# A change to a kernel

A Trainium2 kernel in raw Bass. Each change is traced through the code before it is run; then its result is given, and at the end why.

## The inputs

From the reference program:

~~~python
kernel_name = 'mk_macaron_d4_jaxref_r8_2a4abe'
~~~

The reference program's inputs, by name, type and shape:

~~~text
L0_attn_w: float32 [16, 256, 128]
L0_attn_Wq: float32 [128, 128]
L0_attn_Wk: float32 [128, 128]
L0_attn_Wv: float32 [128, 128]
L0_attn_Wr: float32 [128, 128]
L0_attn_u_bias: float32 [16, 8]
L0_attn_v_bias: float32 [16, 8]
L0_ffn_bn_gamma: float32 [128]
L0_ffn_bn_beta: float32 [128]
L0_ffn_w_q: float32 [2048, 128]
L0_ffn_keys_p: float32 [8, 32, 2, 128]
L0_ffn_down: float32 [8192, 128]
L0_ffn_up: float32 [8192, 128]
L1_attn_W_qkv: float32 [384, 128]
L1_attn_W_o: float32 [128, 128]
L1_ffn_wqkv: float32 [2, 128, 1536]
L1_ffn_q_scale: float32 [2, 64]
L1_ffn_k_scale: float32 [2, 64]
L1_ffn_wo: float32 [2, 512, 128]
L1_ffn_ln_g: float32 [2, 128]
L1_ffn_ln_b: float32 [2, 128]
L1_ffn_w1: float32 [2, 128, 682]
L1_ffn_b1: float32 [2, 682]
L1_ffn_w2: float32 [2, 341, 128]
L1_ffn_b2: float32 [2, 128]
L2_attn_W_q: float32 [128, 128]
L2_attn_W_k: float32 [128, 128]
L2_attn_W_v: float32 [128, 128]
L2_attn_b_q: float32 [128]
L2_attn_b_k: float32 [128]
L2_attn_b_v: float32 [128]
L2_ffn_router_w: float32 [128, 64]
L2_ffn_gate_w: float32 [64, 128, 64]
L2_ffn_up_w: float32 [64, 128, 64]
L2_ffn_down_w: float32 [64, 64, 128]
L2_ffn_shared_gate_w: float32 [128, 64]
L2_ffn_shared_up_w: float32 [128, 64]
L2_ffn_shared_down_w: float32 [64, 128]
L3_attn_latent_queries: float32 [1, 64, 16, 8]
L3_attn_W_k: float32 [128, 128]
L3_attn_W_v: float32 [128, 128]
L3_attn_W_g: float32 [1024, 128]
L3_attn_W_p: float32 [128, 128]
L3_ffn_w_gate: int32 [384, 128]
L3_ffn_w_up: int32 [384, 128]
L3_ffn_w_down: int32 [128, 384]
~~~

## The kernel

This version passes the check below. Parts that the changes do not touch are left out, as marked.

~~~python
from contextlib import ExitStack
import numpy as np
import concourse.bass as bass
from concourse import mybir
F32 = mybir.dt.float32
I32 = mybir.dt.int32
U32 = mybir.dt.uint32
ALU = mybir.AluOpType
ACT = mybir.ActivationFunctionType
AX = mybir.AxisListType.X
ds = bass.ds
P = 128
D = 128
NB = 16
L = 256
# ... lines 16 to 18 left out
BLK = 512
# ... lines 20 to 40 left out
def constants():
# ... lines 42 to 67 left out
    half = np.arange(0, 64, 2, dtype=f)
    inv = (1.0 / 10000.0 ** (half / f(64))).astype(f).astype(np.float64)
    base = ((half + 0.4 * 64) / (1.4 * 64)).astype(np.float64)
# ... lines 71 to 158 left out
def layer_norm(nc, tag, X, XN, ones_mean, eps, learned=None):
    with Phase(nc, tag) as ph:
# ... lines 161 to 163 left out
        at = [slice(s * BLK, (s + 1) * BLK) for s in range(NBLK)]
# ... lines 165 to 170 left out
        with nc.Block() as block:
# ... lines 172 to 212 left out
            def _(act):
# ... lines 214 to 216 left out
                for half in range(2):
                    part = range(half * NBLK // 2, (half + 1) * NBLK // 2)
# ... lines 219 to 229 left out
def full_attention(nc, tag, R, XN, A, W, ident):
    scale = D ** -0.5
    with Phase(nc, tag) as ph:
        xs = ph.sb("xs", [P, L])
        qT, kT = ph.sb("qT", [P, L]), ph.sb("kT", [P, L])
        V = ph.sb("V", [P, 2, D])
        S, E = ph.sb("S", [P, 2, L]), ph.sb("E", [P, 2, L])
        ET = ph.sb("ET", [P, 2, 2, P])
# ... lines 238 to 243 left out
        OT = ph.ps("OT", [P, 2, 512])
        names = ("loaded cleared staged projected v_made v_copied qk_ready scored shifted exped summed shared turned "
                 "turned_copied valued trip_done passed").split()
        sm = {n: ph.sem(n) for n in names}
        with nc.Block() as block:
# ... lines 249 to 258 left out
            def _(pe):
                pe.wait_ge(sm["loaded"], 64)
                with pe.Fori(0, NB) as b:
# ... lines 262 to 277 left out
                    for t in range(2):
                        pe.wait_ge(sm["turned_copied"], 2 * b + t + 1)
                        for c in range(2):
                            o = pe.matmul(OT[:, t, 0:P], V[:, c, :], ET[:, t, c, :], start=c == 0, stop=c == 1)
                        o.then_inc(sm["valued"], 1)
            @block.scalar
            def _(act):
                act.wait_ge(sm["loaded"], 64)
                with act.Fori(0, NB) as b:
# ... lines 287 to 291 left out
                    act.activation(V[:, :, :], VP[:, 0:L].rearrange("p (t c) -> p t c", t=2), ACT.Copy).then_inc(sm["v_copied"], 1)
# ... lines 293 to 296 left out
                    for t in range(2):
                        act.wait_ge(sm["turned"], 2 * b + t + 1)
                        act.activation(ET[:, t, :, :], TU[:, t, 0:L].rearrange("p (c q) -> p c q", c=2),
                                       ACT.Copy).then_inc(sm["turned_copied"], 1)
            @block.vector
            def _(dve):
# ... lines 303 to 305 left out
                with dve.Fori(0, NB) as b:
# ... lines 307 to 319 left out
                    dve.wait_ge(sm["valued"], 2 * b + 2)
                    at = R[:, seq].rearrange("p (t q) -> p t q", t=2)
                    dve.scalar_tensor_tensor(at, OT[:, :, 0:P], bias[:, 2:3], at, ALU.add, ALU.add).then_inc(sm["trip_done"], 1)
PART_OF_Q = (0, 0, 1, 0, 2, 1, 1, 2)
PART_OF_K = (0, 1, 0, 2, 0, 1, 2, 1)
def strip_attention(nc, tag, kind, R, XN, A, W, ident, shifted=None):
    rel = kind == "rel"
    NH, HD, G, WIN = 16, 8, 8, 384
    NW = 3 if rel else 2
    BF = mybir.dt.bfloat16
    scale = HD ** -0.5
    BEGIN, TAIL, PAIRS = G - 1, G - 1, NB * G
    NT = 1 if rel else 2
    blocks = [(0, 0), (1, 0), (0, 1), (1, 1)] if rel else [(0, 0), (1, 0), (1, 1)]
    keys = (lambda t: L) if rel else (lambda t: P * (t + 1))
    with Phase(nc, tag) as ph:
        xs = ph.sb("xs", [P, L])
        wq, wk, wv = (ph.sb(n, [P, P]) for n in ("wq", "wk", "wv"))
        spread = ph.sb("spread", [P, 2, 3, G, 2, 8, 8], BF)
        whole, rest1, rest2 = (ph.sb(n, [P, NW, L]) for n in ("whole", "rest1", "rest2"))
        part = ph.sb("part", [P, 2, 3, NW, L], BF)
        strips = ph.sb("strips", [P, G, NW, L + 2], BF)
        S, E = ph.sb("S", [P, 2, 2, 2, L]), ph.sb("E", [P, 2, 2, 2, L])
        least = ph.sb("least", [P, 2, 2, 2])
        ET = ph.sb("ET", [P, 2, 4, len(blocks), P])
        V = ph.sb("V", [P, 2, 2, NH, 32])
# ... lines 346 to 349 left out
        OT = ph.ps("OT", [P, 2, L])
        PJ, EX = ph.ps("PJ", [P, 512]), ph.ps("EX", [P, 512])
        if rel:
# ... lines 353 to 355 left out
            RP = ph.sb("RP", [P, G, 2 * L], BF)
# ... lines 357 to 364 left out
        names = ("loaded cleared prepared staged projected prepped crossed parts_made split spread_qk spread_v strips_qk "
                 "strips_v x_made x_kept scored shifted exped turned et_copied valued ot_kept backed recips normed o_turned o_copied "
                 "final added v_made v_copied rp_made rp_kept rp_split rp_spread rp_ready passed").split()
        sm = {n: ph.sem(n) for n in names}
        written = [[ph.sem(f"written{i}{t}") for t in range(2)] for i in range(2)] if rel else None
        landed = [[ph.sem(f"landed{i}{t}") for t in range(2)] for i in range(4)] if rel else None
        loads = 16 * (7 if rel else 8)
        def until(eng, sem, value):
            if not isinstance(value, int) or value > 0:
                eng.wait_ge(sem, value)
# ... lines 375 to 386 left out
        with nc.Block() as block:
            @block.sync
            def _(sp):
# ... lines 390 to 392 left out
                if not rel:
# ... lines 394 to 428 left out
            def _(pool):
                pool.memset(spread[:, :, :, :, :, :, :].rearrange("p w k g r c d -> p (w k g r c d)"), 0.0).then_inc(sm["prepared"], 1)
                pool.memset(strips[:, :, :, :], 0.0).then_inc(sm["cleared"], 1)
                pool.memset(V[:, :, :, :, :], 0.0).then_inc(sm["cleared"], 1)
                pool.wait_ge(sm["cleared"], 2)
                pool.memset(V[:, :, :, :, HD:HD + 1], 1.0).then_inc(sm["cleared"], 1)
                pool.wait_ge(sm["prepared"], 1)
                for w, parts_of in enumerate((PART_OF_Q, PART_OF_K)):
                    for c in range(8):
                        o = pool.tensor_copy(spread[:, w, parts_of[c], :, :, c, :],
                                             ident[:, :].rearrange("p (g r d) -> p g r d", g=G, r=2))
# ... lines 440 to 455 left out
                def split(n, par):
                    if not rel:
# ... lines 458 to 460 left out
                    if not isinstance(n, int) or n > 1:
                        pool.wait_ge(sm["spread_qk"], G * (n - 1))
                        if rel:
                            pool.wait_ge(sm["spread_v"], G * (n - 1))
# ... lines 465 to 467 left out
                if rel:
                    pool.wait_ge(sm["rp_kept"], 1)
                    pool.sem_inc(sm["passed"], 1)
                    two = (lambda x: x[:, 0:2, :].rearrange("p w n -> p (w n)"))
                    in_parts(sm["rp_split"], two(whole), (two(rest1), two(rest2)), [rpart[:, k, :] for k in range(3)], 0)
                    pool.wait_ge(sm["rp_split"], 5)
                stage(0)
                split(0, 0)
                stage(1)
                split(1, 1)
                with pool.Fori(0, NB // 2 - 1) as i:
                    for s in range(2):
                        stage(2 * i + s + 2)
                        split(2 * i + s + 2, s)
            @block.tensor
            def _(pe):
                pe.wait_ge(sm["loaded"], loads)
                pe.wait_ge(sm["prepared"], 2)
                pe.wait_ge(sm["cleared"], 3)
                if rel:
                    pe.matmul(EX[:, :], wr[:, :], emb[:, :], start=True, stop=True).then_inc(sm["rp_made"], 1)
                    pe.wait_ge(sm["rp_split"], 5)
                    for g in range(G):
                        if g >= 2:
                            pe.wait_ge(sm["rp_ready"], g - 1)
                        for n in range(3):
                            o = pe.matmul(XP[:, g % 2, :], spread[:, 1, n, g, :, :, :], rpart[:, n, :], start=n == 0, stop=n == 2)
                        o.then_inc(sm["rp_spread"], 1)
                    pe.wait_ge(sm["rp_ready"], G)
                def distance_rows(b, j, t):
                    if not rel or not exists(b, j):
                        return
                    p = 16 * b + j
                    if t == 0:
                        until(pe, sm["strips_v"], p + 1)
                    until(pe, sm["x_kept"], 2 * p + t)
                    g, own = j % G, P * (t + 1)
                    for at, first, n, row in ((0, 2 * L - own, own, t * P), (own, 0, WIN - own, t * P + 1)):
                        for h in range(2):
                            rows = slice(64 * h, 64 * h + 64)
                            o = pe.matmul(XP[:, h, at:at + n], strips[rows, g, 2, row:row + P], RP[rows, g, first:first + n],
                                          start=True, stop=True)
                    o.then_inc(sm["x_made"], 1)
                def scores(b, j):
                    if not exists(b, j):
                        return
                    p, g = 16 * b + j, j % G
                    until(pe, sm["strips_qk"], p + 1)
                    until(pe, sm["shifted"], 4 * p)
                    for t in range(2):
                        for h in range(2):
                            rows = slice(64 * h, 64 * h + 64)
                            o = pe.matmul(SC[:, h, t, 0:keys(t)], strips[rows, g, 0, t * P:(t + 1) * P],
                                          strips[rows, g, 1, 0:keys(t)], start=True, stop=True)
                    o.then_inc(sm["scored"], 1)
                def turn(b, j, h):
                    if not exists(b, j):
                        return
                    p = 16 * b + j
                    until(pe, sm["exped"], 4 * p + 2 * h + 2)
                    until(pe, sm["et_copied"], 2 * p + h + 1 - NT)
                    for i, (t, c) in enumerate(blocks):
                        o = pe.transpose(TU[:, h % NT, i, :], E[:, j % 2, h, t, c * P:(c + 1) * P], ident[:, :])
                    o.then_inc(sm["turned"], 1)
                def spread_out(b, j, which):
                    if not exists(b, j):
                        return
                    p, g, n = 16 * b + j, j % G, 2 * b + j // G
                    if which == "qk":
                        until(pe, sm["strips_v" if rel else "strips_qk"], p)
                        until(pe, sm["split"], 5 * n + 5)
                        for w in range(2):
                            for k in range(3):
                                o = pe.matmul(PJ[:, w * L:(w + 1) * L], spread[:, w, k, g, :, :, :], part[:, j // G % 2, k, w, :],
                                              start=k == 0, stop=k == 2)
                        o.then_inc(sm["spread_qk"], 1)
                    elif rel:
                        until(pe, sm["strips_qk"], p + 1)
                        for k in range(3):
                            o = pe.matmul(PJ[:, 0:L], spread[:, 0, k, g, :, :, :], part[:, j // G % 2, k, 2, :],
                                          start=k == 0, stop=k == 2)
                        o.then_inc(sm["spread_v"], 1)
                def values(b, j):
# ... lines 551 to 567 stand in the diff
                        o = pe.transpose(EX[:, q * P:(q + 1) * P], OTs[:, q, t * P:(t + 1) * P], ident[:, :])
                    o.then_inc(sm["backed"], 1)
                def project(n, left, right):
                    pe.matmul(EX[:, 0:L], left[:, :], xs[:, :], start=True, stop=True)
                    return pe.matmul(EX[:, L:2 * L], right[:, :], xs[:, :], start=True, stop=True)
                def make_values(n):
                    for t in range(2):
                        o = pe.matmul(EX[:, t * P:(t + 1) * P], xs[:, t * P:(t + 1) * P], wv[:, :], start=True, stop=True)
                    o.then_inc(sm["v_made"], 1)
                def turn_out(n):
                    for t in range(2):
                        o = pe.transpose(EX[:, t * P:(t + 1) * P], O[:, t, :, :], ident[:, :])
                    return o
                def extras(b, j):
                    g, n = j % G, 2 * b + j // G
                    if g == 7 and inside(b, n + 2):
                        until(pe, sm["staged"], n + 3)
                        until(pe, sm["v_copied"], n + 2)
                        project(n + 2, wq, wk).then_inc(sm["projected"], 1)
                    if g == 0 and inside(b, n + 1) and not rel:
                        until(pe, sm["parts_made"], 2 * n + 3)
                        project(n + 1, wqx, wkx).then_inc(sm["crossed"], 1)
                    if g in (2, 3) and inside(b, n - 1):
                        if g == 2:
                            until(pe, sm["ot_kept"], 2 * n)
                            if inside(b, n + 1):
                                until(pe, sm["prepped" if rel else "parts_made"], n + 2 if rel else 2 * n + 4)
                        until(pe, sm["normed"], 2 * n - 4 + g)
                        turn_back(n - 1, g - 2)
                    if g == 4 and inside(b, n - 1):
                        until(pe, sm["normed"], 2 * n)
                        turn_out(n - 1).then_inc(sm["final" if rel else "o_turned"], 1)
                    if g == 5 and inside(b, n - 1) and not rel:
                        until(pe, sm["o_copied"], n)
                        pe.matmul(EX[:, 0:L], wo[:, :], oT[:, :], start=True, stop=True).then_inc(sm["final"], 1)
                    if g == 6 and inside(b, n + 1):
                        until(pe, sm["prepped" if rel else "parts_made"], n + 2 if rel else 2 * n + 4)
                        until(pe, sm["added"], n + 1)
                        make_values(n + 1)
                def rel_step(b, j):
                    distance_rows(b, j + 3, 0)
# ... lines 609 to 616 stand in the diff
                    extras(b, j)
# ... lines 618 to 625 stand in the diff
                steps(pe, rel_step if rel else rope_step)
            @block.scalar
            def _(act):
                if rel:
                    for g in range(1, G, 2):
                        act.wait_ge(sm["rp_spread"], g + 1)
                        act.wait_ge(sm["rp_ready"], g)
                        act.activation(RP[:, g, :], XP[:, 1, :], ACT.Copy).then_inc(sm["rp_ready"], 1)
                def keep_rows(b, j, t):
                    if not rel or not exists(b, j):
                        return
                    until(act, sm["x_made"], 2 * (16 * b + j) + t + 1)
                    until(act, written[j % 2][t], 16 * (8 * b + j // 2))
# ... lines 639 to 645 stand in the diff
                    if exists(b, j):
                        until(act, sm["spread_qk"], 16 * b + j + 1)
                        act.activation(strips[:, j % G, 0:2, 0:L], PJ[:, :].rearrange("p (w n) -> p w n", w=2),
                                       ACT.Copy).then_inc(sm["strips_qk"], 1)
                def raise_up(b, j, h):
                    if not exists(b, j):
                        return
                    p = 16 * b + j
                    until(act, sm["turned"], 2 * (p - 1))
                    for t in range(2):
                        until(act, sm["shifted"], 4 * p + 2 * h + t + 1)
                        act.activation(E[:, j % 2, h, t, 0:keys(t)], S[:, j % 2, h, t, 0:keys(t)], ACT.Exp,
# ... lines 658 to 675 stand in the diff
                steps(act, step)
            @block.vector
            def _(dve):
                dve.sem_inc(sm["added"], 1)
                dve.wait_ge(sm["loaded"], loads)
                if rel:
                    dve.wait_ge(sm["rp_made"], 1)
                    dve.tensor_copy(whole[:, 0:2, :], EX[:, :].rearrange("p (w n) -> p w n", w=2)).then_inc(sm["rp_kept"], 1)
                    for g in range(0, G, 2):
                        dve.wait_ge(sm["rp_spread"], g + 1)
                        if g > 0:
                            dve.wait_ge(sm["rp_ready"], g)
                        dve.tensor_copy(RP[:, g, :], XP[:, 0, :]).then_inc(sm["rp_ready"], 1)
                def shift(b, j, h):
                    if not exists(b, j):
                        return
                    p = 16 * b + j
                    if h == 0:
                        until(dve, sm["scored"], p + 1)
                        until(dve, sm["exped"], 4 * (p - 1))
                    for t in range(2):
                        if rel and h == 0:
                            dve.wait_ge(landed[j % 4][t], 16 * (4 * b + j // 4 + 1))
                        add = BD[:, j % 4, t, :, h] if rel else mask[:, t, 0:keys(t)]
                        dve.sem_inc(sm["passed"], 1)
                        dve.tensor_tensor_reduce(S[:, j % 2, h, t, 0:keys(t)], SC[:, h, t, 0:keys(t)], add, -scale, 3e38,
                                                 ALU.add, ALU.min, least[:, j % 2, h, t:t + 1]).then_inc(sm["shifted"], 1)
                def keep_turned(b, j, h):
# ... lines 704 to 710 stand in the diff
                        until(dve, sm["spread_v"], 16 * b + j + 1)
# ... lines 712 to 718 stand in the diff
                    rows = EX[:, :].rearrange("p (h c) -> p h c", h=NH)
                    until(dve, sm["backed"], 2 * n + t + 1)
                    until(dve, sm["final"], n)
                    dve.reciprocal(rec[:, t, :], rows[:, :, HD]).then_inc(sm["recips"], 1)
                    dve.wait_ge(sm["recips"], 2 * n + t + 1)
                    share = rec[:, t, :].rearrange("p (h o) -> p h o", o=1).broadcast_to([P, NH, HD])
                    dve.tensor_tensor(O[:, t, :, :], rows[:, :, 0:HD], share, ALU.mult).then_inc(sm["normed"], 1)
                def prepare(n):
                    until(dve, sm["projected"], n + 1)
                    until(dve, sm["split"], 5 * n)
                    dve.tensor_scalar(whole[:, 0, :], EX[:, 0:L], ub[:, 0:1], None, ALU.add)
                    dve.tensor_copy(whole[:, 1, :], EX[:, L:2 * L])
                    dve.tensor_scalar(whole[:, 2, :], EX[:, 0:L], vb[:, 0:1], None, ALU.add).then_inc(sm["prepped"], 1)
                def rotate(n, x):
                    until(dve, sm["projected" if x == 0 else "crossed"], n + 1)
                    until(dve, sm["prepped"], n)
                    table = rt[:, x, :].rearrange("p (o n) -> p o n", o=1).broadcast_to([P, 2, L])
                    dve.tensor_tensor(cross[:, x, :, :], EX[:, :].rearrange("p (w n) -> p w n", w=2), table,
                                      ALU.mult).then_inc(sm["parts_made"], 1)
                def residual(n):
                    until(dve, sm["final"], n + 1)
                    dve.tensor_tensor(R[:, ds(n * L, L)], EX[:, 0:L], R[:, ds(n * L, L)], ALU.add).then_inc(sm["added"], 1)
                def step(b, j):
                    g, n = j % G, 2 * b + j // G
                    shift(b, j, 0)
                    if not rel:
                        shift(b, j, 1)
                    if g in (2, 6) and rel:
                        keep_out(b, n - (g == 2), int(g == 2))
                    keep_turned(b, j - 1, 0)
                    if g == 0 and inside(b, n + 1):
                        if rel:
                            prepare(n + 1)
                        else:
                            rotate(n + 1, 0)
                    if g == 1 and inside(b, n + 1) and not rel:
                        rotate(n + 1, 1)
                    if g in (3, 4) and inside(b, n - 1):
                        normalize(n - 1, g - 3)
                    if g == (5 if rel else 6) and inside(b, n - 1):
                        residual(n - 1)
                    if rel:
                        shift(b, j, 1)
                    keep_turned(b, j - 1, 1)
                    keep_strips(b, j + 5)
                steps(dve, step)
def window_attention(nc, tag, R, A, W, ident):
    NH, HD, VW = 8, 64, 512
    BF = mybir.dt.bfloat16
    with Phase(nc, tag) as ph:
        xs = ph.sb("xs", [P, 2, L])
        wq, wk, wv = (ph.sb(n, [P, VW]) for n in ("wq", "wk", "wv"))
        wo = ph.sb("wo", [P, 4, D])
        tab = ph.sb("tab", [P, 2, 2, 2, HD])
        qs = ph.sb("qs", [P, 2, 2, HD])
        band = ph.sb("band", [P, 2, L])
        identb = ph.sb("identb", [P, P], BF)
        mask0, mask1 = ph.sb("mask0", [P, 4, P], BF), ph.sb("mask1", [P, 2, 192], BF)
        back = ph.sb("back", [P, 1])
        sq, m1, m2 = (ph.sb(n, [P, 2, NH, HD]) for n in ("sq", "m1", "m2"))
        ssum, clipped, log, inv, near, fine = (ph.sb(n, [P, 2, 2 * NH]) for n in ("ssum", "clipped", "log", "inv", "near", "fine"))
        qk = ph.sb("qk", [P, 2, 2, NH, HD])
        QKT = ph.sb("QKT", [P, 2, 4, L])
        E0, E1 = ph.sb("E0", [P, NH, P]), ph.sb("E1", [P, NH, L])
        nmax = ph.sb("nmax", [P, 16])
        ETa, ETb = ph.sb("ETa", [P, 4, P]), ph.sb("ETb", [P, 4, P])
        V = ph.sb("V", [P, 2, 2, NH, HD + 1])
        rec = ph.sb("rec", [P, 16])
        O = ph.sb("O", [P, 2, 4, 2, HD])
        oT = ph.sb("oT", [P, 4, L])
        PJ, S, TU, OV = (ph.ps(n, [P, 2, 512]) for n in ("PJ", "S", "TU", "OV"))
        names = ("loaded cleared tables back_set staged qk_made v_made squared m_made ssummed clipped logged inverted "
                 "doubled halved refined rotated qk_ready v_copied scored maxed exped turned0 turned1 copied0 "
                 "copied1 valued recips normed final added").split()
        sm = {n: ph.sem(n) for n in names}
        loads = 16 * 7
        LAST = NB - 1
        flat = (lambda ap: ap.rearrange("p w (h c) -> p w h c", c=HD))
        def first(n):
            return isinstance(n, int) and n == 0
        def last_one(n):
            return isinstance(n, int) and n == LAST
        def use(n, k):
            if first(n) and k == 0:
# ... lines 803 to 812 left out
        with nc.Block() as block:
# ... lines 814 to 823 left out
            def _(pool):
                pool.memset(xs[:, :, :], 0.0).then_inc(sm["cleared"], 1)
                pool.memset(E1[:, :, :], 0.0).then_inc(sm["cleared"], 1)
                pool.memset(V[:, :, :, :, :], 1.0).then_inc(sm["cleared"], 1)
# ... lines 828 to 840 left out
                def rotate(n, t, turned):
                    pool.wait_ge(sm["m_made"], 2 * n + t + 1)
                    if not first(n):
# ... lines 844 to 873 left out
            def _(pe):
# ... lines 875 to 882 left out
                def values(n, par):
                    pe.wait_ge(sm["squared"], 2 * n + 3)
                    for t in range(2):
                        last = pe.matmul(PJ[:, t, :], xs[:, par, t * P:(t + 1) * P], wv[:, :], start=True, stop=True)
                    last.then_inc(sm["v_made"], 1)
                def score(n, u):
                    if not (first(n) and u == 0):
# ... lines 890 to 902 left out
                def turn(bank, at, blocks):
                    if not (isinstance(at, int) and at == 0):
                        pe.wait_ge(sm[f"copied{bank}"], at)
                    for i, block_ in enumerate(blocks):
                        last = pe.transpose(TU[:, bank, i * P:(i + 1) * P], block_, ident[:, :])
                    last.then_inc(sm[f"turned{bank}"], 1)
                def turn_unit(n, u):
                    pe.wait_ge(sm["exped"], 3 * n + u + 1)
                    for k in range(2):
                        if u == 0:
                            blocks = [E0[:, 4 * k + i, :] for i in range(4)]
                        else:
                            blocks = [E1[:, 4 * (u - 1) + 2 * k + i // 2, i % 2 * P:(i % 2 + 1) * P] for i in range(4)]
                        turn(k, use(n, 2 * u), blocks)
# ... lines 917 to 932 left out
                def attend(n, par, u):
                    pe.wait_ge(sm["v_copied"], n + 1)
                    for k in range(2):
                        pe.wait_ge(sm[f"copied{k}"], use(n, 2 * u) + 1)
                        ET = (ETa, ETb)[k]
                        if u == 0:
                            for i in range(4):
                                last = pe.matmul(OV[:, k, i * 65:(i + 1) * 65], ET[:, i, :], V[:, par, 0, 2 * i + k, :],
                                                 start=True, stop=True)
                        else:
                            for g in range(2):
                                h = 2 * g + k
                                for c in range(2):
                                    last = pe.matmul(OV[:, u - 1, h * 65:(h + 1) * 65], ET[:, 2 * g + c, :],
                                                     V[:, par, c, 4 * (u - 1) + h, :], start=c == 0, stop=c == 1)
                    last.then_inc(sm["valued"], 1)
# ... lines 949 to 957 left out
                values(0, 0)
                turn_qk(0, 1, 1)
                def sequence(n, par):
# ... lines 961 to 967 left out
                    if not first(n):
# ... lines 969 to 973 left out
                    if not first(n):
# ... lines 975 to 985 left out
                    if not last_one(n):
                        values(n + 1, 1 - par)
                        turn_qk(n + 1, 1, use(n, 5))
                    if not first(n):
# ... lines 990 to 995 left out
            def _(act):
                act.preload_act_table_set("natural_log_exp_and_others")
                act.wait_ge(sm["back_set"], 1)
                def square(n, t):
                    act.wait_ge(sm["m_made"], 2 * n + t + 1)
                    if not (first(n) and t == 0):
                        act.wait_ge(sm["ssummed"], 2 * n + t)
                    act.activation(sq[:, :, :, :], flat(PJ[:, :, :]), ACT.Square).then_inc(sm["squared"], 1)
                def invert(n, t):
# ... lines 1005 to 1007 left out
                    if not first(n):
# ... lines 1009 to 1023 left out
                def copy_values(n, par):
                    act.wait_ge(sm["v_made"], n + 1)
                    act.activation(V[:, par, :, :, 0:HD], flat(PJ[:, :, :]), ACT.Copy).then_inc(sm["v_copied"], 1)
                def half(w, t):
# ... lines 1028 to 1033 left out
                copy(0, 0, half(1, 0))
# ... lines 1035 to 1037 left out
                copy(0, 1, half(1, 1))
                invert(1, 0)
                def sequence(n, par):
                    copy(0, use(n, 0), ETa[:, :, :])
                    exponentials(n, 1)
                    if not first(n):
# ... lines 1044 to 1048 left out
                    if not last_one(n):
                        invert(n + 1, 1)
                        copy(1, use(n, 3), half(0, 0))
                        copy(0, use(n, 3), half(1, 0))
                        square(n + 2, 0)
                    copy(0, use(n, 4), ETa[:, :, :])
                    if not last_one(n):
                        exponentials(n + 1, 0)
                        copy(0, use(n, 5), half(1, 1))
# ... lines 1058 to 1062 left out
            def _(dve):
                dve.wait_ge(sm["tables"], 9)
                def multiply(n, t):
                    dve.wait_ge(sm["qk_made"], 2 * n + t + 1)
                    if not (first(n) and t == 0):
# ... lines 1068 to 1074 left out
                def sum_squares(n, t):
# ... lines 1076 to 1078 left out
                    if not first(n):
                        dve.wait_ge(sm["refined"], 2 * n + t - 1)
                    dve.tensor_scalar(clipped[:, t, :], ssum[:, t, :], 1e-24, None, ALU.max).then_inc(sm["clipped"], 1)
                def refine(n, t):
# ... lines 1083 to 1087 left out
                    if not first(n):
# ... lines 1089 to 1100 left out
                def normalize(n, u):
                    dve.wait_ge(sm["valued"], 3 * n + u + 1)
# ... lines 1103 to 1135 left out
                def sequence(n, par):
# ... lines 1137 to 1141 left out
                    if not first(n):
# ... lines 1143 to 1148 left out
                    if not first(n):
# ... lines 1150 to 1164 left out
def gated_ffn(nc, tag, kind, R, XN, W):
# ... lines 1166 to 1170 left out
    with Phase(nc, tag) as ph:
# ... lines 1172 to 1174 left out
        G, UP = ph.ps("G", [P, 2, BLK]), ph.ps("UP", [P, 2, BLK])
        OUT = ph.ps("OUT", [P, U, BLK])
        names = "loaded weights_ready gate_made up_made gated hidden out_made trip_done".split()
        sm = {n: ph.sem(n) for n in names}
# ... lines 1179 to 1184 left out
        with nc.Block() as block:
# ... lines 1186 to 1201 left out
            def _(pe):
# ... lines 1203 to 1205 left out
                with pe.Fori(0, NBLK // U) as g:
# ... lines 1207 to 1213 left out
                    for k in range(U * NC):
# ... lines 1215 to 1219 left out
                        pe.matmul(G[0:width[c], k % 2, :], wg[:, cols], x, start=True, stop=True).then_inc(sm["gate_made"], 1)
# ... lines 1221 to 1225 left out
            def _(act):
                act.wait_ge(sm["loaded"], loads)
                with act.Fori(0, NBLK // U) as g:
                    act.wait_ge(sm["trip_done"], g + 1)
                    for k in range(U * NC):
# ... lines 1231 to 1235 left out
                        if gelu:
                            act.activation(gate_on[0:w, k % 2, :], G[0:w, k % 2, :], ACT.Gelu,
                                           bias=bg[0:w, c:c + 1]).then_inc(sm["gated"], 1)
                        else:
                            act.activation(gate_on[0:w, k % 2, :], G[0:w, k % 2, :], ACT.Silu).then_inc(sm["gated"], 1)
# ... lines 1241 to 1277 left out
def latent_attention(nc, tag, X, XN, A, W, ident):
    scale = 8 ** -0.5
    NP_ = 8
    with Phase(nc, tag) as ph:
# ... lines 1282 to 1289 left out
        V = ph.sb("V", [P, P])
# ... lines 1291 to 1302 left out
        sm = {n: ph.sem(n) for n in names}
# ... lines 1304 to 1307 left out
        with nc.Block() as block:
# ... lines 1309 to 1331 left out
            def _(pe):
# ... lines 1333 to 1358 left out
                with pe.Fori(0, NB) as b:
# ... lines 1360 to 1368 left out
                    for i in range(NP_):
                        o = pe.matmul(SC[:, i // 4, (i % 4) * P:(i % 4 + 1) * P], prT[:, i, :], V[:, :], start=True, stop=True)
# ... lines 1371 to 1393 left out
            def _(act):
                def copy_values(n):
                    act.wait_ge(sm["v_made"], n + 1)
                    act.activation(V[:, :], PV[:, 0:P], ACT.Copy).then_inc(sm["v_copied"], 1)
# ... lines 1398 to 1482 left out
def product_key_experts(nc, tag, X, XN, A, W, ident, eps):
    NH, NK, E = 8, 32, 1024
# ... lines 1485 to 1509 left out
        sm = {n: ph.sem(n) for n in names}
# ... lines 1511 to 1687 left out
        before = ph.sb("before", [P, 2, NE])
# ... lines 1689 to 1691 left out
        sm = {n: ph.sem(n) for n in names}
# ... lines 1693 to 1809 left out
        sm = {n: ph.sem(n) for n in names}
# ... lines 1811 to 1879 left out
        sm = {n: ph.sem(n) for n in names}
# ... lines 1881 to 1971 left out
        sm = {n: ph.sem(n) for n in names}
# ... lines 1973 to 2042 left out
def build(nc, a, out):
# ... lines 2044 to 2046 left out
    with ExitStack() as ctx:
# ... lines 2048 to 2092 left out
        strip_attention(nc, "l0att", "rel", X, XN, C, pick("L0_attn_", q="Wq", k="Wk", v="Wv", r="Wr", u="u_bias", v_bias="v_bias"),
# ... lines 2094 to 2110 left out
def laid_out(inputs):
    w = {n: np.asarray(v) for n, v in inputs.items()}
    a = {"L0_attn_w": w["L0_attn_w"]}
    def crossed(m, half):
        return m.reshape(-1, 2, half, m.shape[-1])[:, ::-1].reshape(m.shape)
# ... lines 2116 to 2160 left out
~~~

## The check

Each version is built for the chip and then run in the instruction-level simulator with its race detector on. The run must end, and the outputs must be finite and agree with the reference within bounds. A version can fail by a data race, a semaphore race, a deadlock, NaN or inf, wrong values, a read of memory that it has not written, or a refusal by the build. The simulator fills memory that was never written with NaN and refuses most reads of bytes that still belong to an earlier tile.

## Change 1, to the kernel above

~~~diff
--- before.py
+++ after.py
@@ -551,17 +551,17 @@
                     if not exists(b, j):
                         return
                     g, n = j % G, 2 * b + j // G
-                    if g in (1, 5):
+                    if g in (0, 4):
                         until(pe, sm["ot_kept"], 2 * n + g // 4)
-                    if g == 1:
+                    if g == 0:
                         until(pe, sm["v_copied"], n + 1)
                     until(pe, sm["et_copied"], 2 * (16 * b + j) + 2)
                     for c in range(2):
                         first = 0 if rel or c == 0 else P
-                        for h in range(4):
-                            i = blocks.index((first // P, c))
-                            o = pe.matmul(OT[32 * h:32 * h + 32, g // 2 % 2, first:L], V[:, j // G % 2, c, 2 * g - 2 + h, :],
-                                          ET[:, j // 2 % 2, h, i:i + 2 - first // P, :], start=c == 0, stop=c == 1)
+                        for h in range(2):
+                            i, at = blocks.index((first // P, c)), 64 * (j % 2) + 32 * h
+                            o = pe.matmul(OT[at:at + 32, g // 2 % 2, first:L], V[:, j // G % 2, c, 2 * g + h, :],
+                                          ET[:, j // 2 % 2, 2 * (j % 2) + h, i:i + 2 - first // P, :], start=c == 0, stop=c == 1)
                     o.then_inc(sm["valued"], 1)
                 def turn_back(n, t):
                     for q in range(4):
@@ -609,8 +609,7 @@
                     spread_out(b, j + 5, "qk")
                     turn(b, j - 1, 0)
                     distance_rows(b, j + 3, 1)
-                    if j % 2 == 1:
-                        values(b, j - 2)
+                    values(b, j - 2)
                     turn(b, j - 1, 1)
                     scores(b, j + 1)
                     spread_out(b, j + 5, "v")
@@ -618,8 +617,7 @@
                 def rope_step(b, j):
                     turn(b, j - 1, 0)
                     turn(b, j - 1, 1)
-                    if j % 2 == 1:
-                        values(b, j - 2)
+                    values(b, j - 2)
                     scores(b, j + 1)
                     spread_out(b, j + 5, "qk")
                     extras(b, j)
@@ -639,7 +637,7 @@
                     act.activation(XS[:, j % 2, t, :, :].rearrange("p c h -> p h c"), XP[:, :, 0:WIN], ACT.Copy).then_inc(sm["x_kept"], 1)
                 def keep_out(b, n, half):
                     if inside(b, n):
-                        until(act, sm["valued"], 4 * n + 2 * half + 2)
+                        until(act, sm["valued"], 8 * n + 4 * half + 4)
                         until(act, sm["backed"], 2 * n)
                         act.activation(OTs[:, 2 * half:2 * half + 2, :], OT[:, :, :], ACT.Copy).then_inc(sm["ot_kept"], 1)
                 def keep_strips(b, j):
@@ -658,18 +656,18 @@
                                        bias=least[:, j % 2, h, t:t + 1], scale=-1.0).then_inc(sm["exped"], 1)
                 def step(b, j):
                     g, n = j % G, 2 * b + j // G
+                    if not rel and g in (2, 6):
+                        keep_out(b, n - (g == 2), int(g == 2))
                     keep_rows(b, j + 3, 0)
                     raise_up(b, j, 0)
                     keep_strips(b, j + 5)
                     keep_rows(b, j + 3, 1)
-                    if not rel and g in (2, 6):
-                        keep_out(b, n - (g == 2), int(g == 2))
                     if not rel and g == 5 and inside(b, n - 1):
                         until(act, sm["o_turned"], n)
                         act.activation(oT[:, :], EX[:, 0:L], ACT.Copy).then_inc(sm["o_copied"], 1)
                     if g == 7 and inside(b, n + 1):
                         until(act, sm["v_made"], n + 2)
-                        until(act, sm["valued"], 4 * n + 2)
+                        until(act, sm["valued"], 8 * n + 4)
                         act.activation(V[:, (j // G + 1) % 2, :, :, 0:HD],
                                        EX[:, 0:L].rearrange("p (c h d) -> p c h d", c=2, h=NH), ACT.Copy).then_inc(sm["v_copied"], 1)
                     raise_up(b, j, 1)
@@ -704,7 +702,7 @@
                     if exists(b, j):
                         p = 16 * b + j
                         until(dve, sm["turned"], 2 * p + h + 1)
-                        until(dve, sm["valued"], 8 * b + j // 2 - 1)
+                        until(dve, sm["valued"], 16 * b + j - 3)
                         dve.tensor_copy(ET[:, j // 2 % 2, 2 * (j % 2) + h, :, :], TU[:, h % NT, 0:len(blocks), :]).then_inc(sm["et_copied"], 1)
                 def keep_strips(b, j):
                     if rel and exists(b, j):
@@ -712,7 +710,7 @@
                         dve.tensor_copy(strips[:, j % G, 2, 0:L], PJ[:, 0:L]).then_inc(sm["strips_v"], 1)
                 def keep_out(b, n, half):
                     if inside(b, n):
-                        until(dve, sm["valued"], 4 * n + 2 * half + 2)
+                        until(dve, sm["valued"], 8 * n + 4 * half + 4)
                         until(dve, sm["backed"], 2 * n)
                         dve.tensor_copy(OTs[:, 2 * half:2 * half + 2, :], OT[:, :, :]).then_inc(sm["ot_kept"], 1)
                 def normalize(n, t):
~~~

### Trace

1. Hunks in order:
- `values`: one call now serves one pair (2 heads) instead of two pairs (4 heads). It touches the OT partitions, the V head index, the ET index, and the `ot_kept` and `v_copied` waits, which move from g 1, 5 / 1 to g 0, 4 / 0. `valued` rises once per pair.
- `rel_step` and `rope_step`: `values(b, j - 2)` runs on every step instead of odd steps.
- Scalar `keep_out`: `valued` target becomes `8 * n + 4 * half + 4`.
- Scalar `step`: rope's `keep_out` moves to the head of the step, and the V copy waits for `8 * n + 4`.
- Vector `keep_turned`: waits `16 * b + j - 3`.
- Vector `keep_out`: same new target.

2. Do the operands still address the same heads? Old g=1 covered heads 0..3: h=0,1 at partitions 0 and 32 with ET index 0,1, and h=2,3 at 64 and 96 with ET index 2,3. New g=0 has heads `2 * g + h` = 0,1, `at` = 0,32, ET index 0,1. New g=1 has heads 2,3, `at` = 64,96, ET index 2,3. For g=6,7 the heads are 12..15, as old g=7 gave. `g // 2 % 2` is 0,0,1,1,0,0,1,1, and the old odd g gave 0,1,0,1 per couple, so the slots match. `j // 2 % 2` is shared by both members of a couple. For negative arguments, j=-2 and -1 give g=6,7, ET slot 1, V slot 1 and n=2b-1, consistent with pairs 14 and 15 of the previous trip.

3. Accumulation: OT is [P,2,256] fp32, exactly one 2 KiB bank. The Trainium skill's PSUM page says a `first_mm` matmul clears bits, not data, over the bank in the 32-partition quadrants it writes. Is a group open in the same quadrant when another starts? In a call, c=0 starts quadrants `at` for h=0 and h=1, which are different, and c=1 then adds to each. Both close before the next call. A later start at slot 1 clears the bits of the finished slot 0, whose data stays. In rope, c=0 covers 0:L and c=1 adds to 128:L. Between pairs j%2=0 and 1 the quadrants are disjoint. Closed.

4. Counts of `valued`: after pair p (counted over the phase) it is p+1. It is placed on the last matmul, and the TensorE page states that MATMULs start and complete in program order.
- `keep_out(n, 0)`: 8n+4, pairs 8n..8n+3 done, so both OT slots are whole.
- `keep_out(n, 1)`: 8n+8, all eight pairs.
- n=0 gives 4 and 8; n=7 gives 60 and 64; n=15 gives 124 and 128, and 128 is the final total.

5. ET reuse: `keep_turned` for pair p writes `ET[:, j // 2 % 2, 2 * (j % 2) + h]`, whose previous reader was pair p-4. The count proving that is p-3, which is `16 * b + j - 3`. p=4 waits 1, p=5 waits 2, p=127 waits 124. The old couple-wide wait is replaced by one that matches the narrower region. In the other direction, `values` still waits `et_copied` 2p+2, which is both halves of its own pair.

6. OT overwrite: does the first new writer wait? Pair 8n (g=0) waits `ot_kept` 2n, reached by `keep_out(n-1, 1)`. Pair 8n+4 waits 2n+1, reached by `keep_out(n, 0)`. The other pairs follow in queue order. For the whole-bank read, the next write comes only after `ot_kept`, and the read begins only after the last writer, so no bank collision remains.

7. Deadlock question, rel. Pair 8n's values runs at PE step 8n+2, one step earlier than before, and needs vector's `keep_out` in vector step 8n+2.
- That `keep_out` waits `valued` 8n, given by PE step 8n+1 (`values` of pair 8n-1), and `backed` 2(n-1), which is old.
- Before it stands `shift(b, j, 0)`, needing `scored` 8n+3. That is issued by `scores(b, j + 1)` in PE step 8n+1. Its `landed` rows were made at PE step 8n-1.
- Vector step 8n+1 ends with `keep_strips(j + 5)`, whose `spread_v` comes from PE step 8n+1.
None needs PE work after the blocked point. The PE lines ahead of it in step 8n+2 need `x_kept` 16n+11 (scalar's first action in step 8n+2, fed by `distance_rows(…, 0)`), `strips_v` 8n+7 (vector step 8n+1) and `exped` 4(8n+1)+2 (scalar step 8n+1). Scalar's `keep_rows(…, 1)` needs the second distance rows, which precede `values`. The same holds at 8n+6 with `valued` 8n+4 from PE step 8n+5. No cycle.

8. Deadlock question, rope. PE step 8n+2 runs turns, `values`, scores, then `spread_out(b, j + 5, "qk")`. Scalar's `keep_strips(j + 5)` waits for that spread. Would scalar's `keep_out` sit behind it? In the old position, yes: PE would wait for `ot_kept`, scalar for `spread_qk`. The moved block, now ahead of `raise_up` and `keep_strips`, avoids exactly this. At its new place it needs `valued` 8n from PE step 8n+1. The turns before `values` need `exped` 4(8n+1)+4, finished in scalar step 8n+1. At g=6 scalar's prior step needs `o_turned` n, issued at PE g=4. It closes.

9. Did moving it lose an ordering? `keep_out` reads OT and writes OTs, and keeps its own `valued` and `backed` waits. At g=6, `backed` 2n means both `turn_back` calls of n-1 are done (PE g=2,3), so the overwritten OTs have been read. `raise_up` and `keep_strips` carry no wait protecting OT or OTs.

10. The new even-step call waits `et_copied` 2(j-2)+2. Adjacent turns already ask for that: rel `turn(j-1, 0)` waits 2(j-1), and rope `turn(j-1, 1)` waits 2(j-1). No new dependence on vector arises.

11. V reuse: the copy for block n+1 overwrites the slot of block n-1 after `valued` 8n+4, beyond the 8n needed. It sits at scalar g=7, and that count is reached at PE g=5. `v_copied` n+1 is awaited at g=0, so pairs g=1..7 follow in queue order. V's zero and one columns are behind `cleared` 3, which PE awaits.

12. Ends: `exists`, `inside` and `steps` are left out. The old schedule already reached pair 127 at step 129 (odd), so step 128 for pair 126 lies inside the same tail. The sync and some pool lines are left out, and no printed line there waits on `valued`.

13. Weighing: all printed users of `valued` were rescaled, and each reuse wait matches its region. The riskiest access is pair 8n overwriting OT one step earlier. It is closed by `until(pe, sm["ot_kept"], 2 * n + g // 4)`, with the relocated `keep_out` preventing the rope cycle. The version should pass.

Verdict before the run: it passes the check (chance of passing: 91 in 100).

### Result

The version passed the check. It also gave the right result on a Trainium2 chip.

## Why change 1 passed

A near version deadlocked:

~~~text
DeadlockException: Deadlock detected!
simulate(): machine quiescent with 7 timeline(s) still parked — deadlock:
  Core 0: ACT waits for PE, PE waits for ACT.
  The program has branches, so an instruction said to be still to come may never run.
  Core 0: ACT is stuck at I-12968 (Activation, kernel.py:646): l1att_spread_qk (Sem109) is 11 and must be >= 12. PE I-11780 (Matmult, kernel.py:541) would add 1, but comes 16 instructions after I-11762, where PE is stuck; 20 more instructions would add to it.
[cut]
~~~

From that version to this one:

~~~diff
--- before.py
+++ after.py
@@ -657,10 +657,10 @@
                 def step(b, j):
                     g, n = j % G, 2 * b + j // G
+                    if not rel and g in (2, 6):
+                        keep_out(b, n - (g == 2), int(g == 2))
                     keep_rows(b, j + 3, 0)
                     raise_up(b, j, 0)
                     keep_strips(b, j + 5)
                     keep_rows(b, j + 3, 1)
-                    if not rel and g in (2, 6):
-                        keep_out(b, n - (g == 2), int(g == 2))
                     if not rel and g == 5 and inside(b, n - 1):
                         until(act, sm["o_turned"], n)
~~~

The easiest place to break is the rope pass, whose `keep_out` is on the scalar engine. Pair 8n+4 (g=4) now waits `until(pe, sm["ot_kept"], 2 * n + g // 4)` in PE step 8n+6, before that step's `spread_out(b, j + 5, "qk")`. The scalar's `keep_strips(b, j + 5)` waits for that spread, so `keep_out` must come ahead of it; the moved `if not rel and g in (2, 6):` puts it there. At g=6 it then needs `valued` 8n+4, from pair 8n+3 in PE step 8n+5, and `backed` 2n, from g=3.

The near version kept the block after `keep_strips`. Its message has ACT in l1att waiting for `spread_qk` 12, with the adding Matmult 16 instructions beyond where PE is stuck. A target of 12 is pair 11, that is step 6, where PE likely stands at pair 4's wait for `ot_kept` 1, owed by the `keep_out` behind ACT's own wait. The deciding rule comes from the code, with the message agreeing: each engine's stream reaches a later instruction only after its earlier waits. In rel the copy is on the vector engine, and `valued` targets and OT quadrants were rescaled consistently.

The trace in hindsight. Step 8 decided it: it named this very cycle, PE waiting for `ot_kept` and scalar for `spread_qk`, and the moved block that breaks it. Step 12 rested on the left-out `exists`, `inside` and `steps`; the pass settles that doubt for the simulator, and the separate chip run gave the right result. Steps 3 to 6 recount correctly, for example `keep_out` targets 60 and 64 at n=7, and `16 * b + j - 3` equal to 124 at pair 127.

To carry over. When a consumer is moved to an earlier step and its buffer-free wait now precedes another product of the same step, check that the engine freeing the buffer does so before it waits for that product.
